# A change to a kernel

A Trainium2 kernel in raw Bass. Each change is traced through the code before it is run; then its result is given, and at the end why.

## The inputs

The reference program's inputs, by name, type and shape:

~~~text
L0_attn_x: float32 [16, 512, 128]
L0_attn_Wq: float32 [128, 128]
L0_attn_Wk: float32 [128, 128]
L0_attn_Wv: float32 [128, 128]
L0_ffn_gate_w: float32 [128, 8]
L0_ffn_gate_b: float32 [8]
L0_ffn_w1: float32 [8, 128, 512]
L0_ffn_b1: float32 [8, 512]
L0_ffn_w2: float32 [8, 512, 128]
L0_ffn_b2: float32 [8, 128]
L1_attn_W_qkv: float32 [384, 128]
L1_ffn_router_W: float32 [128, 8]
L1_ffn_router_b: float32 [8]
L1_ffn_W1: float32 [8, 128, 512]
L1_ffn_b1: float32 [8, 512]
L1_ffn_W2: float32 [8, 512, 128]
L1_ffn_b2: float32 [8, 128]
~~~

## The kernel

This version passes the check below. Parts that the changes do not touch are left out, as marked.

~~~python
from contextlib import ExitStack
import concourse.bass as bass
from concourse import mybir
P = 128
ALU = mybir.AluOpType
ACT = mybir.ActivationFunctionType
AX = mybir.AxisListType
F32 = mybir.dt.float32
F16 = mybir.dt.float16
I32 = mybir.dt.int32
U32 = mybir.dt.uint32
RSQRT_SEED = 0x5F3759DF
def past(engine, sem, value):
    if not (isinstance(value, int) and value <= 0):
        engine.wait_ge(sem, value)
def in_pairs(engine, n, body, peeled=1):
    for b in range(2 * peeled):
        body(b, b // 2, b % 2)
    with engine.Fori(peeled, n // 2 - 1) as j:
        for p in range(2):
            body(2 * j + p, j, p)
    for p in range(2):
        body(n - 2 + p, n // 2 - 1, p)
def within(b, n):
    return not isinstance(b, int) or 0 <= b < n
def build(nc, x_d, wq_d, wk_d, wv_d, gate_w, gate_b, ew1, eb1, ew2, eb2, wqkv_d, router_w, router_b,
          fw1, fb1, fw2, fb2, out_d):
    NB, TB, D = x_d.shape
    E, _, FF = ew1.shape
    NH = 16
    DH = D // NH
    K = TB // P
    NT = NB * K
    NU = NB // 2
    NJ = NU // 2
    KU = 2 * K
    KH = K // 2
    C = FF // P
    TS = 2 * P
    MT = NT * P // TS + E - 1
# ... lines 41 to 44 left out
    MTP = MT + 1
    LN_EPS, L2_EPS, K_EPS = 1e-5, 1e-12, 1e-6
# ... lines 47 to 51 left out
    with ExitStack() as ctx:
        def sb(name, shape, dt):
            return ctx.enter_context(nc.sbuf_tensor(name, shape, dt))
        def sem(name):
            return ctx.enter_context(nc.semaphore(name))
# ... lines 57 to 62 left out
        b2 = sb("b2", [P, E, D], F32)
# ... lines 64 to 70 stand in the diff
        tile_no = sb("tile_no", [P, MTP], F32)
        xgt = sb("xgt", [P, RING, 2, TS], F16)
# ... lines 73 to 78 left out
        wqkv16 = sb("wqkv16", [P, 2, 3 * D], F16)
# ... lines 80 to 82 left out
        work = sb("work", [P, 2, KU * D], F32)
        stats = sb("stats", [P, 2, KU, 6], F32)
# ... lines 85 to 90 left out
        lg = sb("lg", [P, NT, E], F32)
        best = sb("best", [P, NT], F32)
        expert = sb("expert", [P, NT], F32)
        second = sb("second", [P, NT // 2], F32)
# ... lines 95 to 100 stand in the diff
        token = sb("token", [P, NT], U32)
# ... lines 102 to 105 left out
        prob = sb("prob", [P, 2, TB], F32)
        pt16 = sb("pt16", [P, 2, 2, K, P], F16)
        nmax = sb("nmax", [P, K], F32)
# ... lines 109 to 122 stand in the diff
        h16 = sb("h16", [P, 2, 2, C, TS], F16)
        y_sb = prob[:, :, :].rearrange("p a n -> p (a n)").rearrange("p (s t d) -> p s t d", t=2, d=D)
# ... lines 125 to 129 left out
        scratch = start_f32
# ... lines 131 to 134 left out
        bank = ctx.enter_context(nc.psum_tensor("bank", [P, 8, 512], F32))
        s_const = sem("s_const")
# ... lines 137 to 140 left out
        s_prep = sem("s_prep")
        s_prep_mm = sem("s_prep_mm")
        s_step = sem("s_step")
        s_slots = sem("s_slots")
        s_out = [sem(f"s_out{p}") for p in range(2)]
        NORM_STEPS = 5
        NEWTON = 3
# ... lines 148 to 163 stand in the diff
            i = b + 2 - l
            v = slots[:, i:i + 1, :] if isinstance(i, int) else slots[:, bass.ds(i, 1), :]
            return v.bitcast(F16).rearrange("p o (h n) -> p (o h) n", h=2)
        def att(l, b):
            i = b + 1 - l
            v = slots[:, i:i + 1, :] if isinstance(i, int) else slots[:, bass.ds(i, 1), :]
            return v.rearrange("p o (k d) -> p (o k) d", k=K)
# ... lines 171 to 197 left out
        def _(sp_):
# ... lines 199 to 236 left out
            def experts(l):
                def step(s):
# ... lines 239 to 241 left out
                    sp_.dma_start_transpose(xgt[:, r, :, :], src[:, 0:2 * D]).then_inc(L[l][f"ld{r}"], 16)
                    past(sp_, L[l][f"st{r}"], 32 * j)
# ... lines 244 to 249 stand in the diff
                    step(s)
                for r in range(RING):
                    sp_.wait_ge(L[l][f"st{r}"], 32 * len(range(r, MT, RING)))
# ... lines 253 to 275 left out
        def _(pool):
            g = nc.gpsimd
            g.memset(pad_rows, 0).then_inc(s_const, 1)
# ... lines 279 to 284 stand in the diff
            g.memset(v_one[:], 1.0).then_inc(s_const, 1)
            g.iota(from_last[:], [[-1, E]], base=E, channel_multiplier=0,
                   allow_small_or_imprecise_dtypes=True).then_inc(s_const, 1)
# ... lines 288 to 304 stand in the diff
                            pattern=[[DH, NH]], channel_multiplier=-1).then_inc(s_const, 1)
            g.tensor_copy(ident16[:], ident32[:]).then_inc(s_const, 1)
            g.tensor_copy(xn16[:, :, 2 * D:ROW].bitcast(U32), token[:].unsqueeze(2)).then_inc(s_const, 1)
            def weights_high(l, w1, w2):
                for e in range(E):
# ... lines 310 to 343 stand in the diff
                    past(pool, L[l][f"scat{t % 4}"], 16 * (t // 4))
                    g.indirect_dma_start(rows_d[l][:, :], bass.IndirectOffsetOnAxis(pos[:, t:t + 1], 0),
                                         xn16[:, t, :], None).then_inc(L[l][f"scat{t % 4}"], 16)
            def experts(l):
                S = L[l]
                for s in range(MT):
# ... lines 350 to 352 left out
                    for t in range(2):
                        g.indirect_dma_start(y_d[l][:, :], bass.IndirectOffsetOnAxis(ids[:, r, t:t + 1], 0),
                                             y_sb[:, s % 4, t, :], None, bounds_check=NT * P - 1,
                                             oob_is_err=False).then_inc(S[f"st{r}"], 16)
# ... lines 357 to 367 stand in the diff
        def _(act):
            a = nc.scalar
            def t_high(b, p):
                act.wait_ge(L[0]["t_mm"], b + 1)
                a.activation(t16[:, p, 0, :], bank[:, 7, :], ACT.Copy).then_inc(L[0]["t_hi"], 1)
            def v_high(b, p):
# ... lines 374 to 379 stand in the diff
                    act.wait_ge(*y_in(0, u))
                    a.activation(y_all[u], y_all[u], ACT.Silu, scale=2.0).then_inc(S["silu"], 1)
# ... lines 382 to 429 left out
                for p in range(2):
# ... lines 431 to 438 stand in the diff
                    act.wait_ge(S["rmax"], u + 1)
                    past(act, S["pt"], u - 1)
                    a.activation(prob[:, q % 2, :], bank[:, q, :], ACT.Exp, bias=nmax[:, q:q + 1],
                                 accum_out=rsum[:, q:q + 1]).then_inc(S["expd"], 1)
                def result(b, u, q):
                    if isinstance(u, int) and u == 0:
                        act.wait_ge(s_zeroed[0], 16)
                    act.wait_ge(S["rcp"], u + 1)
# ... lines 447 to 459 stand in the diff
                        u = K * b + q
# ... lines 461 to 467 stand in the diff
                            t_high(b + 1, 1 - p)
                        act.wait_ge(S["pt"], u + 1)
# ... lines 470 to 476 left out
                result(NB - 1, NT - 2, 2)
# ... lines 478 to 529 stand in the diff
                    for g in range(2):
                        act.wait_ge(S["up"], 2 * u + g + 1)
                        past(act, S["h_lo"], 2 * u - 1 + g)
                        for c in range(2):
                            n = 2 * g + c
                            a.activation(h32[:, g, c * TS:c * TS + TS],
                                         bank[:, 2 + 2 * (r % 2) + g, c * TS:c * TS + TS],
                                         ACT.Gelu if l == 0 else ACT.Relu,
                                         bias=b1[:, l, e, n:n + 1].rearrange("p o c -> p (o c)")).then_inc(S["h"], 1)
# ... lines 539 to 541 left out
                    a.activation(h16[:, r % 2, 0, 2:4, :].rearrange("p c n -> p (c n)"), h32[:, 1, :],
# ... lines 543 to 549 stand in the diff
                    e = step(u, u, e, u < TURN - 1)
# ... lines 551 to 576 left out
        def _(dve):
            v = nc.vector
            count = [0]
            def link(ins):
                count[0] += 1
                ins.then_inc(s_step, 1)
                dve.wait_ge(s_step, count[0])
            def pair(dst, src):
# ... lines 585 to 591 stand in the diff
                dve.wait_ge(s_prep_mm, 1)
# ... lines 593 to 600 left out
            def weights_low(l, e, w, slot, uses):
                one = slice(e, e + 1) if isinstance(e, int) else bass.ds(e, 1)
                t = (w1_16, w2_16[:].rearrange("p e h c d -> p e h (c d)"))[w][:, one, :, :]
                dve.wait_ge(L[l][f"w_in{slot}"], 16 * uses)
                v.tensor_tensor(t[:, :, 1, :], w_in[:, slot:slot + 1, :], t[:, :, 0, :], ALU.subtract).then_inc(
                    L[l]["w_lo"], 1)
            def t_low(b, p):
                dve.wait_ge(L[0]["t_hi"], b + 1)
                v.tensor_tensor(t16[:, p, 1, :], bank[:, 7, :], t16[:, p, 0, :], ALU.subtract).then_inc(L[0]["t_lo"], 1)
# ... lines 610 to 618 left out
                    v.tensor_tensor(y, y, unit_att(0, u), ALU.mult).then_inc(S["times_att"], 1)
                    dve.wait_ge(S["times_att"], u + 1)
                    v.tensor_tensor(x, x, y, ALU.add).then_inc(S["added"], 1)
# ... lines 622 to 635 left out
                    v.tensor_tensor(between, of[:, :, 1], of[:, :, 4], ALU.subtract).then_inc(S["norm_step"], 1)
                    v.tensor_tensor(within_halves, of[:, :, 2], of[:, :, 5], ALU.add).then_inc(S["norm_step"], 1)
                    v.tensor_tensor(nw_a[:], of[:, :, 1], of[:, :, 4], ALU.add).then_inc(S["norm_step"], 1)
# ... lines 639 to 664 left out
                        v.tensor_tensor(w, y, y, ALU.mult).then_inc(S["newton"], 1)
# ... lines 666 to 688 left out
                        v.tensor_copy(hl[:, :, 0, :], xnf[:, p, :, :]).then_inc(S["hi"], 1)
                    dve.wait_ge(S["hi"], u + 1)
                    v.tensor_tensor(hl[:, :, 1, :], xnf[:, p, :, :], hl[:, :, 0, :], ALU.subtract).then_inc(S["lo"], 1)
# ... lines 692 to 731 left out
            def choose(l, half):
# ... lines 733 to 751 left out
                def hot():
                    if l == 0:
                        link(v.tensor_tensor(chosen, chosen, second[:], ALU.min))
                    if l == 1:
                        v.tensor_tensor(values, values, spread(top_value), ALU.subtract).then_inc(S["under_top"], 1)
                    v.tensor_tensor(one, spread(chosen), from_last_of_all, ALU.is_equal).then_inc(S["onehot"], 1)
                def begin():
                    dve.wait_ge(S["lg"], NU // 2 * (half + 1))
                    top_mask()
                    first_of(chosen)
                def rest():
                    first_of(second[:])
                if l == 0:
                    return begin, exclude, top_mask, rest, hot
# ... lines 766 to 781 stand in the diff
                def expert_counts():
                    ends = inc_v[:, :, NT - 1]
                    link(v.memset(start, 0.0))
                    link(v.tensor_copy(start[:, 1:E], ends[:, 0:E - 1]))
                    link(v.tensor_tensor(n, ends, start, ALU.subtract))
                    link(v.tensor_scalar(smalli[:, 0, :], n, float(TS - 1), None, ALU.add))
                    link(v.tensor_scalar(smalli[:, 1, :], smalli[:, 0, :], TS.bit_length() - 1, None,
                                         ALU.arith_shift_right))
                def expert_tiles():
                    link(v.tensor_copy(nt, smalli[:, 1, :]))
# ... lines 792 to 827 stand in the diff
                    dve.wait_ge(S["score"], u + 1)
                    past(dve, S["expd"], u - 3)
                    v.tensor_reduce(nmax[:, q:q + 1], bank[:, q, :], AX.X, ALU.max, negate=True).then_inc(S["rmax"], 1)
                begin, exclude, top_mask, rest, hot = choose(0, 0)
# ... lines 832 to 868 left out
                            dve.wait_ge(L[0]["w_hi"], 16 * 2 * E)
# ... lines 870 to 946 stand in the diff
                    hi, lo = (h16[:, r % 2, n, :, :].rearrange("p (g c) n -> p g (c n)", g=2) for n in range(2))
# ... lines 948 to 1002 left out
        def _(pe):
            def product(out, left, right, start=True, stop=True):
                pe.matmul(out, left(0), right(0), start=start, stop=False)
                pe.matmul(out, left(0), right(1), start=False, stop=False)
# ... lines 1007 to 1013 stand in the diff
            m.then_inc(s_prep_mm, 1)
            pe.transpose(bank[:, 7, 0:2 * E * C], b1_rows[:], ident32[0:2 * E * C, 0:2 * E * C]).then_inc(s_prep_mm, 1)
# ... lines 1016 to 1034 left out
            def norm_stage(l):
# ... lines 1036 to 1056 left out
                def body(j):
                    if l == 0 and j == NJ - 2:
                        t_of(0)
                    if l == 0 and j == NJ - 1:
# ... lines 1061 to 1067 stand in the diff
                        turn(2 * j + p, p)
                for j in range(NJ):
                    body(j)
                for p in range(2):
                    if l == 0:
# ... lines 1073 to 1083 stand in the diff
                    pe.wait_ge(S["expd"], u + 1)
# ... lines 1085 to 1097 left out
                def rank_of(b, left):
                    pe.wait_ge(S["onehot"], 2)
                    pe.wait_ge(S["v_lo"], b + 2)
                    pe.matmul(bank[:, 7, :], left[:], onehot[:].rearrange("p t e -> p (t e)"), start=True, stop=True
                              ).then_inc(S["rank"], 1)
                pe.wait_ge(S["xts"], NU)
                pe.wait_ge(S["lg"], NU)
                def body(b, j, p):
                    for q in range(K):
                        u = K * b + q
                        if q == 0 and within(b + 1, NB):
                            t_of(b + 1)
                        if within(u + 2, NT):
                            if q < 2:
                                scores(b, u + 2, q + 2, p)
                            else:
                                scores(b + 1, u + 2, q - 2, 1 - p)
                        turn(u, q)
                        if q == 2 and within(b + 1, NB):
                            v_of(b + 1)
# ... lines 1118 to 1171 stand in the diff
                    pe.wait_ge(S[f"ld{r % RING}"], 32 * (2 * j + r // RING + 1))
# ... lines 1173 to 1187 left out
                def step(s, j, r, before, e, more):
# ... lines 1189 to 1193 left out
                        down(s - 1, r - 1, before)
                    return e, following
                pe.wait_ge(S["routed"], 4)
                pe.wait_ge(S["w_lo"], 2 * E)
                before, e = None, expert_of(pe, 0)
                for s in range(TURN):
                    before, e = step(s, 0, s, before, e, s < TURN - 1)
                with pe.Fori(1, MT // TURN) as j:
# ... lines 1202 to 1233 left out
~~~

## The check

Each version is built for the chip and then run in the instruction-level simulator with its race detector on. The run must end, and the outputs must be finite and agree with the reference within bounds. A version can fail by a data race, a semaphore race, a deadlock, NaN or inf, wrong values, a read of memory that it has not written, or a refusal by the build. The simulator fills memory that was never written with NaN and refuses most reads of bytes that still belong to an earlier tile. The race detector takes semaphore waits and drains, with what follows from them, as order. Queue order serves between TensorE's matmuls and transposes, except in the row-tile case below; on another engine it does not order a compute instruction's write after an earlier compute instruction's read, whatever the distance. It also counts as data races, when nothing orders them, two engines on one PSUM bank and 32-partition quadrant, reads included; two matmuls from different row tiles of one tiling mode into one bank and quadrant; and two Pool instructions in which different Q7 cores both read or both write the same 16 partitions, the cores being counted from each operand's start partition. A wait on an engine's compute instruction covers its earlier compute instructions. Most reads of SBUF or PSUM bytes last written under another tensor's name are refused, padding included.

## Change 1, to the kernel above

~~~diff
--- before.py
+++ after.py
@@ -64,7 +64,7 @@
         ident16 = sb("ident16", [P, P], F16)
         ident32 = sb("ident32", [P, P], F32)
         ones16 = sb("ones16", [P, P], F16)
-        before16 = sb("before16", [P, P], F16)
+        below16 = sb("below16", [P, P], F16)
         headmask = sb("headmask", [P, P], F32)
         headcol = sb("headcol", [P, NH], F32)
         from_last = sb("from_last", [P, E], F32)
@@ -95,6 +95,7 @@
         gate = sb("gate", [P, NT], F32)
         onehot = sb("onehot", [P, NT, E], F16)
         small = sb("small", [P, 8, E], F32)
+        marks = sb("marks", [P, MTP * E + MTP], F32)
         smalli = sb("smalli", [P, 2, E], I32)
         tile_expert = sb("tile_expert", [P, MTP], I32)
         pos = sb("pos", [P, NT], U32)
@@ -109,14 +110,12 @@
         rsum = sb("rsum", [P, K], F32)
         rden = sb("rden", [P, K], F32)
         qk_n = tv[:, :].rearrange("p (b k n) -> p b k n", b=2, k=K)
-        sq = prob[:, :, :].rearrange("p a (k n) -> p a k n", k=KH)
+        sq = prob[:, :, :].rearrange("p a (k n) -> p (a k) n", k=KH)
         sp = work[:, :, :].rearrange("p b (k n) -> p b k n", k=K)
         v_one = sb("v_one", [P, 2, K, D + 2], F32)
         q_t = pt16[:, 0, :, :, :].rearrange("p b k n -> p (b k n)").bitcast(F32)
         kvs = sb("kvs", [P, D + NH], F32)
-        ks = sb("ks", [P, 1], F32)
-        ss = sb("ss", [P, 2, 3, KH * 2 * NH], F32)
-        half30 = sb("half30", [P, 1], F32)
+        ss = sb("ss", [P, 3, K * 2 * NH], F32)
         rdn = sb("rdn", [P, K, NH], F32)
         h32 = pt16[:, :, :, :, :].rearrange("p a b k n -> p (a b k n)").bitcast(F32).rearrange(
             "p (a n) -> p a n", a=2)
@@ -148,16 +147,16 @@
         BESIDE = 3
         assert 2 * BESIDE + E == NB - 2
         NAMES = ["w_in0", "w_in1", "w_hi", "w_lo",
-                 "stats", "norm_step", "r0", "newton", "rstd", "xn", "hi", "lo", "xt", "xts", "logits", "lg", "onehot", "routed", "rank",
+                 "stats", "norm_step", "newton", "rstd", "xn", "hi", "lo", "xt", "xts", "logits", "lg", "onehot", "routed", "rank",
                  "scat0", "scat1", "scat2", "scat3",
                  "up", "h", "h_hi", "h_hi_v", "h_lo", "down", "y_v"
                  ] + [f"{n}{r}" for n in ("ld", "st") for r in range(RING)]
-        ONLY = [["t_mm", "t_hi", "t_lo", "v_mm", "v_hi", "v_lo", "score", "rmax", "expd", "rcp", "pt", "pt_hi",
+        ONLY = [["r0", "t_mm", "t_hi", "t_lo", "v_mm", "v_hi", "v_lo", "score", "rmax", "expd", "rcp", "pt", "pt_hi",
                  "pt_lo", "pv", "att"],
-                ["silu", "times_att", "added", "under_top", "gate_e", "delta"]]
+                ["silu", "times_att", "added", "under_top", "gate_e"]]
         L = [{n: sem(f"{n}_{l}") for n in NAMES + ONLY[l]} for l in range(2)]
-        LIN = {n: sem(f"lin_{n}") for n in ["qkv", "sq_v", "step", "rstep", "rdn", "r0", "qn", "exp", "sp", "kv", "qt", "kvs",
-                                            "qts", "out", "att"]}
+        LIN = {n: sem(f"lin_{n}") for n in ["qk", "v", "sq", "v_one", "norm2", "r0", "newton", "qn", "exp", "sp", "kv", "qt",
+                                            "kvs", "qts", "out", "rdn", "att"]}
         Y_IN = [sem(f"y_in{n}") for n in range(len(LOADS))]
         FIN = {n: sem(f"fin_{n}") for n in ["silu", "times_att", "added"]}
         def xnt(l, b):
@@ -244,6 +243,7 @@
                     sp_.dma_start(ids[:, r, :].unsqueeze(2),
                                   src[:, 2 * D:ROW].bitcast(U32).rearrange("(t p) n -> p t n", p=P),
                                   allow_slow_non_contiguous=True).then_inc(L[l][f"ld{r}"], 16)
+                sp_.wait_ge(L[l]["routed"], 4)
                 for i in range(4):
                     sp_.wait_ge(L[l][f"scat{i}"], 16 * NT // 4)
                 for s in range(MT):
@@ -279,6 +279,7 @@
             pool.wait_ge(s_const, 1)
             g.memset(pad_rows[:, :, D:D + 1], NT * P).then_inc(s_const, 1)
             g.memset(ones16[:], 1.0).then_inc(s_const, 1)
+            g.memset(below16[:], -1.0).then_inc(s_const, 1)
             g.memset(ident32[:], 0.0).then_inc(s_const, 1)
             g.memset(headmask[:], KV_SCALE).then_inc(s_const, 1)
             g.memset(headcol[:], 1.0).then_inc(s_const, 1)
@@ -288,17 +289,17 @@
             g.iota(tile_no[:], [[1, MTP]], base=0, channel_multiplier=0,
                    allow_small_or_imprecise_dtypes=True).then_inc(s_const, 1)
             g.iota(token[:].bitcast(I32), [[TB, NB], [1, K]], base=0, channel_multiplier=K).then_inc(s_const, 1)
-            pool.wait_ge(s_const, 10)
+            pool.wait_ge(s_const, 11)
             g.affine_select(out=ident32[:], in_=ident32[:], compare_op=ALU.not_equal, fill=1.0, base=0,
                             pattern=[[-1, P]], channel_multiplier=1).then_inc(s_const, 1)
-            g.affine_select(out=before16[:], in_=ones16[:], compare_op=ALU.is_gt, fill=0.0, base=0,
-                            pattern=[[1, P]], channel_multiplier=-1).then_inc(s_const, 1)
+            g.affine_select(out=below16[:], in_=below16[:], compare_op=ALU.is_ge, fill=0.0, base=0,
+                            pattern=[[-1, P]], channel_multiplier=1).then_inc(s_const, 1)
             hm = headmask[:, :].rearrange("p (h d) -> p h d", h=NH)
             g.affine_select(out=hm, in_=hm, compare_op=ALU.is_ge, fill=0.0, base=0,
                             pattern=[[-DH, NH], [0, DH]], channel_multiplier=1).then_inc(s_const, 1)
             g.affine_select(out=headcol[:], in_=headcol[:], compare_op=ALU.is_ge, fill=0.0, base=0,
                             pattern=[[-DH, NH]], channel_multiplier=1).then_inc(s_const, 1)
-            pool.wait_ge(s_const, 14)
+            pool.wait_ge(s_const, 15)
             g.affine_select(out=hm, in_=hm, compare_op=ALU.is_ge, fill=0.0, base=DH - 1,
                             pattern=[[DH, NH], [0, DH]], channel_multiplier=-1).then_inc(s_const, 1)
             g.affine_select(out=headcol[:], in_=headcol[:], compare_op=ALU.is_ge, fill=0.0, base=DH - 1,
@@ -310,34 +311,31 @@
                     g.dma_start(w1_16[:, e, 0, :], w1[e]).then_inc(L[l]["w_hi"], 16)
                     g.dma_start(w2_16[:, e, 0, :, :], w2[e].rearrange("(c p) d -> p c d", p=P)).then_inc(
                         L[l]["w_hi"], 16)
-            def slots_of_first_layer():
+            def token_slots(l):
                 tot, incl, rank = (scratch[:, n * NT * E:(n + 1) * NT * E] for n in range(3))
                 inc_v = incl.rearrange("p (e t) -> p e t", e=E)
                 te = incl.rearrange("p (e t) -> p t e", e=E)
                 tt = tot.rearrange("p (t e) -> p t e", e=E)
                 delta = small[:, 4, :]
-                pool.wait_ge(L[0]["routed"], 3)
-                g.tensor_tensor(incl, incl, tot, ALU.subtract).then_inc(s_slots, 1)
-                pool.wait_ge(s_slots, 1)
+                done = 7 * l
+                pool.wait_ge(L[l]["routed"], 3)
                 g.tensor_tensor(inc_v, inc_v, delta.unsqueeze(2).to_broadcast([P, E, NT]), ALU.add).then_inc(s_slots, 1)
-                pool.wait_ge(s_slots, 2)
+                pool.wait_ge(s_slots, done + 1)
                 g.tensor_tensor(tt, te, rank.rearrange("p (t e) -> p t e", e=E), ALU.add).then_inc(s_slots, 1)
-                pool.wait_ge(s_slots, 3)
+                pool.wait_ge(s_slots, done + 2)
                 g.tensor_tensor(tt, tt, onehot[:], ALU.mult).then_inc(s_slots, 1)
-                pool.wait_ge(s_slots, 4)
+                pool.wait_ge(s_slots, done + 3)
                 g.tensor_tensor(tt[:, :, 0:4], tt[:, :, 0:4], tt[:, :, 4:8], ALU.add).then_inc(s_slots, 1)
-                pool.wait_ge(s_slots, 5)
+                pool.wait_ge(s_slots, done + 4)
                 g.tensor_tensor(tt[:, :, 0:2], tt[:, :, 0:2], tt[:, :, 2:4], ALU.add).then_inc(s_slots, 1)
-                pool.wait_ge(s_slots, 6)
+                pool.wait_ge(s_slots, done + 5)
                 g.tensor_tensor(tt[:, :, 0:1], tt[:, :, 0:1], tt[:, :, 1:2], ALU.add).then_inc(s_slots, 1)
-                pool.wait_ge(s_slots, 7)
+                pool.wait_ge(s_slots, done + 6)
                 g.tensor_copy(pos[:].unsqueeze(2), tt[:, :, 0:1]).then_inc(s_slots, 1)
-                pool.wait_ge(s_slots, 8)
+                pool.wait_ge(s_slots, done + 7)
             def scatter(l):
-                if l == 1:
-                    pool.wait_ge(L[1]["routed"], 3)
                 pool.wait_ge(s_zeroed[l], 16)
-                pool.wait_ge(s_const, 18)
+                pool.wait_ge(s_const, 19)
                 pool.wait_ge(L[l]["hi"], NU)
                 pool.wait_ge(L[l]["lo"], NU)
                 for t in range(NT):
@@ -357,11 +355,12 @@
             for u in range(NU):
                 pool.wait_ge(s_x[u], 16)
             weights_high(0, ew1, ew2)
-            slots_of_first_layer()
+            token_slots(0)
             scatter(0)
             experts(0)
             pool.wait_ge(L[1]["added"], NU)
             weights_high(1, fw1, fw2)
+            token_slots(1)
             scatter(1)
             experts(1)
         @block.scalar
@@ -374,6 +373,14 @@
                 act.wait_ge(L[0]["v_mm"], b + 1)
                 a.activation(v16[:, p, 0, :, :], bank[:, 7, :].rearrange("p (k d) -> p k d", k=K),
                              ACT.Copy).then_inc(L[0]["v_hi"], 1)
+            def counts(l, n):
+                S = L[l]
+                act.wait_ge(S["rank"], n)
+                if n == 1:
+                    a.activation(scratch[:, 2 * NT * E:3 * NT * E], bank[:, 7, :], ACT.Copy).then_inc(S["routed"], 1)
+                else:
+                    a.activation(scratch[:, 0:NT * E].rearrange("p (e t) -> p t e", e=E),
+                                 bank[:, 7 - l, :].rearrange("p (t e) -> p t e", e=E), ACT.Copy).then_inc(S["routed"], 1)
             def norm_stage(l):
                 S = L[l]
                 def silu_of(u):
@@ -431,8 +438,6 @@
                     to_sbuf(NU - 2 + p, p)
                 if l == 1:
                     nc.scalar.preload_act_table_set("natural_log_exp_and_others")
-                    act.wait_ge(S["under_top"], 2)
-                    a.activation(lg[:], lg[:], ACT.Exp).then_inc(S["gate_e"], 1)
             def attention():
                 S = L[0]
                 def softmax_exp(u, q):
@@ -447,13 +452,6 @@
                     act.wait_ge(S["pv"], u + 1)
                     a.activation(att(0, b)[:, q, :], bank[:, 6, 0:D], ACT.Copy,
                                  scale=rden[:, q:q + 1]).then_inc(S["att"], 1)
-                def counts(n):
-                    act.wait_ge(S["rank"], n)
-                    if n == 1:
-                        a.activation(scratch[:, 2 * NT * E:3 * NT * E], bank[:, 7, :], ACT.Copy).then_inc(S["routed"], 1)
-                    else:
-                        a.activation(scratch[:, 0:NT * E].rearrange("p (e t) -> p t e", e=E),
-                                     bank[:, 7, :].rearrange("p (t e) -> p t e", e=E), ACT.Copy).then_inc(S["routed"], 1)
                 softmax_exp(0, 0)
                 def body(b, j, p):
                     for q in range(K):
@@ -461,7 +459,7 @@
                         if within(u - 2, NT):
                             result(b if q >= 2 else b - 1, u - 2, (q + 2) % K)
                         if isinstance(b, int) and b in (2, 3) and q == 0:
-                            counts(b - 1)
+                            counts(0, b - 1)
                         if within(u + 1, NT):
                             softmax_exp(u + 1, (q + 1) % K)
                         if q == 0 and within(b + 1, NB):
@@ -478,52 +476,55 @@
                 result(NB - 1, NT - 1, 3)
             def linear_attention():
                 S = LIN
-                def front(b, i, p):
-                    h = 2 * b + i
-                    act.wait_ge(S["qkv"], h + 1)
-                    qkv = bank[:, KH * i:KH * i + KH, :]
-                    past(act, S["step"], 4 * (h - 2) + 1)
-                    a.activation(sq[:, i, :, :], qkv[:, :, 0:2 * D], ACT.Square).then_inc(S["sq_v"], 1)
-                    past(act, S["kv"], b - 1)
-                    a.activation(v_one[:, p, KH * i:KH * i + KH, 0:D], qkv[:, :, 2 * D:3 * D],
-                                 ACT.Copy).then_inc(S["sq_v"], 1)
-                def inv_norm(b, i):
-                    h = 2 * b + i
-                    r = ss[:, i, 1, :]
-                    act.wait_ge(S["step"], 4 * h + 2)
-                    a.activation(r, ss[:, i, 0, :], ACT.Ln, scale=2.0 ** 30).then_inc(S["r0"], 1)
-                    act.wait_ge(S["r0"], 3 * h + 1)
-                    a.activation(r, r, ACT.Exp, scale=-0.5, bias=half30[:, 0:1]).then_inc(S["r0"], 1)
-                    act.wait_ge(S["r0"], 3 * h + 2)
-                    a.activation(ss[:, i, 2, :], r, ACT.Square).then_inc(S["r0"], 1)
-                def softplus(b, i, p):
-                    h = 2 * b + i
-                    act.wait_ge(S["qn"], h + 1)
-                    x = qk_n[:, p, KH * i:KH * i + KH, :]
-                    a.activation(x, x, ACT.Exp).then_inc(S["exp"], 1)
-                    act.wait_ge(S["exp"], h + 1)
-                    a.activation(sp[:, p, KH * i:KH * i + KH, :], x, ACT.Ln, bias=1.0).then_inc(S["sp"], 1)
+                def squares(b, p):
+                    act.wait_ge(S["qk"], b + 1)
+                    past(act, S["norm2"], 2 * b - 1)
+                    a.activation(sq, bank[:, 2 * p:2 * p + 2, :].rearrange("p a (k n) -> p (a k) n", k=KH),
+                                 ACT.Square).then_inc(S["sq"], 1)
+                def inv_norm(b):
+                    r = ss[:, 1, :]
+                    act.wait_ge(S["norm2"], 2 * b + 2)
+                    a.activation(r, ss[:, 0, :], ACT.Ln, scale=2.0 ** 30).then_inc(S["r0"], 1)
+                    act.wait_ge(S["r0"], 2 * b + 1)
+                    a.activation(r, r, ACT.Exp, scale=-0.5).then_inc(S["r0"], 1)
+                def softplus(b, p):
+                    act.wait_ge(S["qn"], b + 1)
+                    past(act, S["qt"], b - 1)
+                    x = qk_n[:, p, :, :]
+                    a.activation(x, x, ACT.Exp, scale=2.0 ** 15).then_inc(S["exp"], 1)
+                    act.wait_ge(S["exp"], b + 1)
+                    a.activation(sp[:, p, :, :], x, ACT.Ln, bias=1.0).then_inc(S["sp"], 1)
                 def q_out(b):
                     act.wait_ge(S["qt"], b + 1)
                     past(act, S["out"], b)
-                    a.activation(q_t[:, :], bank[:, 5, :], ACT.Copy).then_inc(S["qts"], 1)
+                    a.activation(q_t[:, :], bank[:, 6, :], ACT.Copy).then_inc(S["qts"], 1)
+                def values(b, p):
+                    act.wait_ge(S["v"], b + 1)
+                    past(act, S["kv"], b - 1)
+                    a.activation(v_one[:, p, :, 0:D], bank[:, 4, :].rearrange("p (k d) -> p k d", k=K),
+                                 ACT.Copy).then_inc(S["v_one"], 1)
                 def body(b, j, p):
-                    for i in range(2):
-                        if within(b, NB):
-                            inv_norm(b, i)
-                        if i == 0 and within(b, NB):
-                            front(b, 1, p)
-                        if i == 1 and within(b + 1, NB):
-                            front(b + 1, 0, 1 - p)
-                        if i == 0 and within(b - 1, NB):
-                            softplus(b - 1, 1, 1 - p)
-                        if i == 1 and within(b, NB):
-                            softplus(b, 0, p)
-                        if i == 1 and within(b - 1, NB):
-                            q_out(b - 1)
-                front(0, 0, 0)
+                    if within(b + 1, NB):
+                        squares(b + 1, 1 - p)
+                    if isinstance(b, int) and b == 0:
+                        counts(1, 1)
+                        counts(1, 2)
+                    if within(b - 1, NB):
+                        softplus(b - 1, 1 - p)
+                    if within(b - 2, NB):
+                        q_out(b - 2)
+                    if within(b, NB):
+                        values(b, p)
+                    if within(b + 1, NB):
+                        inv_norm(b + 1)
+                    if isinstance(b, int) and b == 1:
+                        act.wait_ge(L[1]["under_top"], 2)
+                        a.activation(lg[:], lg[:], ACT.Exp).then_inc(L[1]["gate_e"], 1)
+                squares(0, 0)
+                inv_norm(0)
                 in_pairs(act, NB, body)
                 body(NB, 0, 0)
+                body(NB + 1, 0, 1)
             def experts(l):
                 S = L[l]
                 def step(u, r, e, more):
@@ -543,7 +544,7 @@
                                  ACT.Copy).then_inc(S["h_hi"], 1)
                     return following
                 nc.scalar.preload_act_table_set("gelu_and_others" if l == 0 else "silu_and_others")
-                act.wait_ge(s_prep, 7)
+                act.wait_ge(s_prep, 6)
                 act.wait_ge(S["routed"], 4)
                 e = expert_of(act, 0)
                 for u in range(TURN):
@@ -585,7 +586,6 @@
                 link(v.tensor_copy(dst[:, 0], src))
                 v.tensor_tensor(dst[:, 1], src, dst[:, 0], ALU.subtract).then_inc(s_prep, 1)
             def small_weights():
-                v.memset(half30[:], 15.0 * 0.6931471805599453).then_inc(s_prep, 1)
                 dve.wait_ge(s_small, 16 * 10)
                 for l in range(2):
                     pair(rw16[:, l], rw32[:, l, :])
@@ -766,16 +766,10 @@
                 return begin, hot
             def routing(l):
                 S = L[l]
-                tot, incl, rank = (scratch[:, n * NT * E:(n + 1) * NT * E] for n in range(3))
-                marks = work[:, 0, 0:MTP * E + MTP] if l == 0 else scratch[:, NT * E:NT * E + MTP * E + MTP]
+                tot, incl = (scratch[:, n * NT * E:(n + 1) * NT * E] for n in range(2))
                 cmp, summed = marks[:, 0:MTP * E].rearrange("p (t e) -> p t e", e=E), marks[:, MTP * E:]
                 inc_v = incl.rearrange("p (e t) -> p e t", e=E)
                 start, n, nt, tc, delta = (small[:, i, :] for i in range(5))
-                def counts():
-                    dve.wait_ge(S["rank"], 1)
-                    v.tensor_copy(tot.rearrange("p (e t) -> p t e", e=E),
-                                  bank[:, 5, :].rearrange("p (t e) -> p t e", e=E)).then_inc(S["routed"], 1)
-                    v.tensor_copy(rank, bank[:, 6, :]).then_inc(S["routed"], 1)
                 def expert_starts():
                     dve.wait_ge(S["routed"], 2)
                     link(v.tensor_tensor_scan(incl, tot, tot, 0.0, ALU.add, ALU.max))
@@ -792,36 +786,14 @@
                     link(v.tensor_tensor_scan(tc, nt, nt, 0.0, ALU.add, ALU.max))
                     link(v.tensor_tensor(delta, tc, nt, ALU.subtract))
                     v.scalar_tensor_tensor(out=delta, in0=delta, scalar=float(TS), in1=start, op0=ALU.mult,
-                                           op1=ALU.subtract).then_inc(*((S["routed"], 1) if l == 0 else (S["delta"], 1)))
-                te = incl.rearrange("p (e t) -> p t e", e=E)
-                tt = tot.rearrange("p (t e) -> p t e", e=E)
-                def all_slots():
-                    dve.wait_ge(S["delta"], 1)
-                    link(v.tensor_tensor(incl, incl, tot, ALU.subtract))
-                    link(v.tensor_tensor(inc_v, inc_v, delta.unsqueeze(2).to_broadcast([P, E, NT]), ALU.add))
-                    link(v.tensor_tensor(tt, te, rank.rearrange("p (t e) -> p t e", e=E), ALU.add))
-                    link(v.tensor_tensor(tt, tt, onehot[:], ALU.mult))
-                    with nc.allow_low_precision(reason="whole numbers below 2^24, summed in float32"):
-                        v.tensor_reduce(pos[:], tt, AX.X, ALU.add).then_inc(S["routed"], 1)
+                                           op1=ALU.subtract).then_inc(S["routed"], 1)
                 def tile_marks():
                     link(v.tensor_tensor(cmp, tile_no[:].unsqueeze(2).to_broadcast([P, MTP, E]),
                                          tc.unsqueeze(1).to_broadcast([P, MTP, E]), ALU.is_ge))
                 def tile_experts():
                     link(v.tensor_reduce(summed, cmp, AX.X, ALU.add))
                     v.tensor_scalar(tile_expert[:], summed, float(E - 1), None, ALU.min).then_inc(S["routed"], 1)
-                    if l == 1:
-                        dve.wait_ge(S["gate_e"], 1)
-                        link(v.tensor_reduce(gate[:], lg[:], AX.X, ALU.add))
-                        link(v.reciprocal(gate[:], gate[:]))
-                if l == 0:
-                    return expert_starts, expert_counts, expert_tiles, tile_marks, tile_experts
-                def starts():
-                    expert_starts()
-                    expert_counts()
-                def tile_numbers():
-                    tile_marks()
-                    tile_experts()
-                return counts, starts, expert_tiles, all_slots, tile_numbers
+                return expert_starts, expert_counts, expert_tiles, tile_marks, tile_experts
             def attention():
                 S = L[0]
                 def row_max(u, q):
@@ -870,77 +842,74 @@
                 in_pairs(dve, NB, body, peeled=BESIDE)
             def linear_attention():
                 S = LIN
-                st = S["step"]
-                def front(b, i):
-                    h = 2 * b + i
-                    dve.wait_ge(S["sq_v"], 2 * h + 1)
-                    norm2 = ss[:, i, 0, :]
-                    v.tensor_reduce(norm2.rearrange("p (k h) -> p k h", k=KH),
-                                    sq[:, i, :, :].rearrange("p k (h d) -> p k h d", d=DH), AX.X, ALU.add
-                                    ).then_inc(st, 1)
-                    dve.wait_ge(st, 4 * h + 1)
-                    v.tensor_scalar(norm2, norm2, L2_EPS * L2_EPS, None, ALU.max).then_inc(st, 1)
-                def normalise(b, i, p):
-                    h = 2 * b + i
-                    norm2, r, w = (ss[:, i, n, :] for n in range(3))
-                    dve.wait_ge(S["r0"], 3 * h + 3)
-                    v.scalar_tensor_tensor(out=w, in0=w, scalar=-0.5, in1=norm2, op0=ALU.mult,
-                                           op1=ALU.mult).then_inc(st, 1)
-                    dve.wait_ge(st, 4 * h + 3)
-                    v.scalar_tensor_tensor(out=r, in0=w, scalar=1.5, in1=r, op0=ALU.add, op1=ALU.mult).then_inc(st, 1)
-                    dve.wait_ge(st, 4 * h + 4)
-                    dve.wait_ge(S["sq_v"], 2 * h + 2)
-                    both = slice(KH * i, KH * i + KH)
-                    v.tensor_tensor(qk_n[:, p, both, :].rearrange("p k (h d) -> p k h d", d=DH),
-                                    bank[:, both, 0:2 * D].rearrange("p k (h d) -> p k h d", d=DH),
-                                    r.rearrange("p (k h) -> p k h", k=KH).unsqueeze(3).to_broadcast(
-                                        [P, KH, 2 * NH, DH]), ALU.mult).then_inc(S["qn"], 1)
+                norm2, r, w = (ss[:, n, :] for n in range(3))
+                def norms(b):
+                    dve.wait_ge(S["sq"], b + 1)
+                    past(dve, S["r0"], 2 * b)
+                    v.tensor_reduce(norm2.rearrange("p (k h) -> p k h", k=K),
+                                    sq.rearrange("p k (h d) -> p k h d", d=DH), AX.X, ALU.add).then_inc(S["norm2"], 1)
+                    dve.wait_ge(S["norm2"], 2 * b + 1)
+                    v.tensor_scalar(norm2, norm2, L2_EPS * L2_EPS, None, ALU.max).then_inc(S["norm2"], 1)
+                def normalise(b, p):
+                    nw = S["newton"]
+                    dve.wait_ge(S["r0"], 2 * b + 2)
+                    v.tensor_tensor(w, norm2, r, ALU.mult).then_inc(nw, 1)
+                    dve.wait_ge(nw, 3 * b + 1)
+                    v.scalar_tensor_tensor(out=w, in0=w, scalar=-(2.0 ** 29), in1=r, op0=ALU.mult,
+                                           op1=ALU.mult).then_inc(nw, 1)
+                    dve.wait_ge(nw, 3 * b + 2)
+                    v.scalar_tensor_tensor(out=r, in0=w, scalar=1.5, in1=r, op0=ALU.add, op1=ALU.mult).then_inc(nw, 1)
+                    dve.wait_ge(nw, 3 * b + 3)
+                    past(dve, S["sp"], b - 1)
+                    v.tensor_tensor(qk_n[:, p, :, :].rearrange("p k (h d) -> p (k h) d", d=DH),
+                                    bank[:, 2 * p:2 * p + 2, :].rearrange("p a (k d) -> p (a k) d", d=DH),
+                                    r.unsqueeze(2).to_broadcast([P, K * 2 * NH, DH]), ALU.mult).then_inc(S["qn"], 1)
                 def state(b):
                     dve.wait_ge(S["kv"], b + 1)
-                    rs = S["rstep"]
-                    v.tensor_scalar(ks[:], bank[:, 4, D:D + 1], K_EPS, None, ALU.add).then_inc(rs, 1)
-                    v.tensor_tensor(kvs[:, 0:D], bank[:, 4, 0:D], headmask[:], ALU.mult).then_inc(rs, 1)
-                    dve.wait_ge(rs, 2 * b + 2)
-                    v.tensor_scalar(kvs[:, D:D + NH], headcol[:], ks[:, 0:1], None, ALU.mult).then_inc(S["kvs"], 1)
+                    past(dve, S["out"], b)
+                    v.tensor_tensor(kvs[:, 0:D], bank[:, 5, 0:D], headmask[:], ALU.mult)
+                    v.scalar_tensor_tensor(out=kvs[:, D:D + NH], in0=bank[:, 5, D:D + 1].to_broadcast([P, NH]),
+                                           scalar=K_EPS, in1=headcol[:], op0=ALU.add, op1=ALU.mult).then_inc(S["kvs"], 1)
                 def result(b):
                     dve.wait_ge(S["out"], b + 1)
-                    rd = S["rdn"]
-                    o = bank[:, 6:8, 0:2 * (D + NH)].rearrange("p a (k n) -> p a k n", k=2)
-                    v.reciprocal(rdn[:, :, :].rearrange("p (a k) h -> p a k h", a=2), o[:, :, :, D:D + NH]).then_inc(rd, 1)
-                    dve.wait_ge(rd, b + 1)
-                    dst = att(1, b)
+                    v.reciprocal(rdn[:, :, :].rearrange("p k h -> p (k h)"), bank[:, 5, 2 * D:2 * D + K * NH]
+                                 ).then_inc(S["rdn"], 1)
+                    dve.wait_ge(S["rdn"], b + 1)
                     if isinstance(b, int) and b == 0:
                         dve.wait_ge(s_zeroed[1], 16)
-                    for i in range(2):
-                        both = slice(2 * i, 2 * i + 2)
-                        ins = v.tensor_tensor(dst[:, both, :].rearrange("p k (h d) -> p k h d", d=DH),
-                                              o[:, i, :, 0:D].rearrange("p k (h d) -> p k h d", d=DH),
-                                              rdn[:, both, :].unsqueeze(3).to_broadcast([P, 2, NH, DH]), ALU.mult)
-                    ins.then_inc(S["att"], 1)
+                    v.tensor_tensor(att(1, b).rearrange("p k (h d) -> p (k h) d", d=DH),
+                                    bank[:, 7, :].rearrange("p (k d) -> p k d", d=DH),
+                                    rdn[:, :, :].rearrange("p k h -> p (k h)").unsqueeze(2).to_broadcast([P, K * NH, DH]),
+                                    ALU.mult).then_inc(S["att"], 1)
                 def body(b, j, p):
-                    for i in range(2):
-                        if within(b - 2, NB):
-                            (state, result)[i](b - 2)
-                        if within(b, NB):
-                            normalise(b, i, p)
-                        if i == 0 and within(b, NB):
-                            front(b, 1)
-                        if i == 1 and within(b + 1, NB):
-                            front(b + 1, 0)
-                        if i == 1 and within(b, NB):
-                            weights_low(1, j, p, p, j + 1)
-                        if isinstance(b, int) and b == 0:
-                            stages[2 * i]()
-                            stages[2 * i + 1]()
+                    if within(b, NB):
+                        normalise(b, p)
+                    if isinstance(b, int) and b == 0:
+                        starts()
+                    if within(b + 1, NB):
+                        norms(b + 1)
+                    if within(b - 2, NB):
+                        state(b - 2)
+                    if within(b - 3, NB):
+                        result(b - 3)
+                    if isinstance(b, int) and b in beside:
+                        for part in beside[b]:
+                            part()
+                    if within(b, NB):
+                        weights_low(1, j, p, p, j + 1)
                 dve.wait_ge(L[1]["w_hi"], 16 * 2 * E)
-                counts, *stages = routing(1)
-                for part in choose(1, 1):
-                    part()
-                counts()
-                front(0, 0)
-                in_pairs(dve, NB, body)
-                body(NB, 0, 0)
-                body(NB + 1, 0, 1)
+                begin, hot = choose(1, 1)
+                starts, expert_counts, expert_tiles, tile_marks, tile_experts = routing(1)
+                beside = {0: (expert_counts, expert_tiles), 2: (tile_marks,), 3: (tile_experts,)}
+                begin()
+                norms(0)
+                hot()
+                in_pairs(dve, NB, body, peeled=2)
+                for b in range(NB, NB + 3):
+                    body(b, 0, b % 2)
+                dve.wait_ge(L[1]["gate_e"], 1)
+                link(v.tensor_reduce(gate[:], lg[:], AX.X, ALU.add))
+                link(v.reciprocal(gate[:], gate[:]))
             def experts(l):
                 S = L[l]
                 def hidden(u, r):
@@ -1007,7 +976,7 @@
                 return pe.matmul(out, left(1), right(0), start=False, stop=stop)
             pe.wait_ge(s_small, 16 * 10)
             pe.matmul(bank[:, 4, 0:D], wsmall[:, 0, :], wsmall[:, 1, :], start=True, stop=True).then_inc(s_prep_mm, 1)
-            pe.wait_ge(s_const, 17)
+            pe.wait_ge(s_const, 18)
             pe.transpose(bank[:, 5, 0:D], wsmall[:, 2, :], ident32[:]).then_inc(s_prep_mm, 1)
             for i in range(3):
                 m = pe.transpose(bank[:, 6, i * D:i * D + D], wsmall[:, 3 + i, :], ident32[:])
@@ -1061,7 +1030,7 @@
                         v_of(0)
                     if within(j - 1, NJ):
                         if l == 0 and j == 1:
-                            pe.wait_ge(s_prep, 7)
+                            pe.wait_ge(s_prep, 6)
                         for p in range(2):
                             logits(2 * j - 2 + p, p)
                     for p in range(2):
@@ -1073,11 +1042,29 @@
                         pe.wait_ge(S["xts"], NU - 1)
                         scores(0, p, p, 0)
                     logits(NU - 2 + p, p)
-            def ranks(l):
-                pe.wait_ge(L[l]["onehot"], 2)
-                oh = onehot[:].rearrange("p t e -> p (t e)")
-                pe.matmul(bank[:, 6, :], before16[:], oh, start=True, stop=True)
-                pe.matmul(bank[:, 5, :], ones16[:], oh, start=True, stop=True).then_inc(L[l]["rank"], 1)
+                    if l == 1:
+                        qk_of(p, p)
+                if l == 1:
+                    pe.wait_ge(S["lg"], NU - 1)
+                    values_of(0)
+                    pe.wait_ge(S["onehot"], 2)
+                    oh = onehot[:].rearrange("p t e -> p (t e)")
+                    pe.matmul(bank[:, 7, :], below16[:], oh, start=True, stop=True).then_inc(S["rank"], 1)
+                    pe.matmul(bank[:, 6, :], ones16[:], oh, start=True, stop=True).then_inc(S["rank"], 1)
+            def qk_of(b, p):
+                past(pe, LIN["qn"], b - 1)
+                x = xnt(1, b)
+                for k in range(K):
+                    m = product(bank[:, 2 * p + k // KH, k % KH * 2 * D:k % KH * 2 * D + 2 * D],
+                                lambda h: x[:, h, k * P:k * P + P], lambda h: wqkv16[:, h, 0:2 * D])
+                m.then_inc(LIN["qk"], 1)
+            def values_of(b):
+                past(pe, LIN["v_one"], b)
+                x = xnt(1, b)
+                for k in range(K):
+                    m = product(bank[:, 4, k * D:k * D + D], lambda h: x[:, h, k * P:k * P + P],
+                                lambda h: wqkv16[:, h, 2 * D:3 * D])
+                m.then_inc(LIN["v"], 1)
             def attention():
                 S = L[0]
                 def turn(u, q):
@@ -1118,54 +1105,47 @@
                         if within(u - 1, NT):
                             weigh(u - 1, (q + 3) % K, p if q else 1 - p)
                         if isinstance(b, int) and b in (1, 2) and q == K - 1:
-                            rank_of(b, (before16, ones16)[b - 1])
+                            rank_of(b, (below16, ones16)[b - 1])
                 in_pairs(pe, NB, body, peeled=2)
                 weigh(NT - 1, K - 1, 1)
             def linear_attention():
                 S = LIN
-                def qkv(b, i):
-                    past(pe, S["qn"], 2 * b + i - 1)
-                    x = xnt(1, b)
-                    for k in range(KH * i, KH * i + KH):
-                        m = product(bank[:, k, 0:3 * D], lambda h: x[:, h, k * P:k * P + P],
-                                    lambda h: wqkv16[:, h, :])
-                    m.then_inc(S["qkv"], 1)
                 def state(b, p):
-                    pe.wait_ge(S["sp"], 2 * b + 2)
+                    pe.wait_ge(S["sp"], b + 1)
+                    pe.wait_ge(S["v_one"], b + 1)
                     past(pe, S["kvs"], b)
                     for k in range(K):
-                        m = pe.matmul(bank[:, 4, 0:D + 2], sp[:, p, k, D:2 * D], v_one[:, p, k, :],
+                        m = pe.matmul(bank[:, 5, 0:D + 2], sp[:, p, k, D:2 * D], v_one[:, p, k, :],
                                       start=k == 0, stop=k == K - 1)
                     m.then_inc(S["kv"], 1)
                     past(pe, S["qts"], b)
                     for k in range(K):
-                        m = pe.transpose(bank[:, 5, k * P:k * P + P], sp[:, p, k, 0:D], ident32[:])
+                        m = pe.transpose(bank[:, 6, k * P:k * P + P], sp[:, p, k, 0:D], ident32[:])
                     m.then_inc(S["qt"], 1)
                 def read(b):
                     pe.wait_ge(S["kvs"], b + 1)
                     pe.wait_ge(S["qts"], b + 1)
                     past(pe, S["att"], b)
                     for k in range(K):
-                        n = (k % 2) * (D + NH)
-                        m = pe.matmul(bank[:, 6 + k // 2, n:n + D + NH], q_t[:, k * P:k * P + P], kvs[:],
+                        q = q_t[:, k * P:k * P + P]
+                        pe.matmul(bank[:, 7, k * D:k * D + D], q, kvs[:, 0:D], start=True, stop=True)
+                        m = pe.matmul(bank[:, 5, 2 * D + k * NH:2 * D + k * NH + NH], q, kvs[:, D:D + NH],
                                       start=True, stop=True)
                     m.then_inc(S["out"], 1)
                 def body(b, j, p):
-                    for i in range(2):
-                        if i == 0 and within(b, NB):
-                            qkv(b, 1)
-                        if i == 1 and within(b + 1, NB):
-                            qkv(b + 1, 0)
-                        if i == 0 and within(b - 2, NB):
-                            read(b - 2)
-                        if i == 1 and within(b - 1, NB):
-                            state(b - 1, 1 - p)
-                qkv(0, 0)
-                ranks(1)
-                pe.wait_ge(L[1]["routed"], 2)
+                    if within(b - 3, NB):
+                        read(b - 3)
+                    if within(b - 2, NB):
+                        if isinstance(b, int) and b == 2:
+                            pe.wait_ge(L[1]["routed"], 2)
+                        state(b - 2, p)
+                    if within(b + 2, NB):
+                        qk_of(b + 2, p)
+                    if within(b + 1, NB):
+                        values_of(b + 1)
                 in_pairs(pe, NB, body, peeled=2)
-                body(NB, 0, 0)
-                body(NB + 1, 0, 1)
+                for b in range(NB, NB + 3):
+                    body(b, 0, b % 2)
             def experts(l):
                 S = L[l]
                 def up(s, j, r, e):
~~~

### Trace

**1. Hunks in order.**
- `before16` becomes `below16`. A new SBUF buffer `marks` is added.
- `sq` becomes [P,4,256]. `ss` loses its half axis. `ks` and `half30` go.
- `r0` moves to layer 0 only, `delta` goes, and the `LIN` list is renewed.
- SP: `wait_ge(L[l]["routed"], 4)` is added before the `scat` waits.
- Pool: one more memset, `s_const` waits +1, `token_slots(l)` for both layers with 7 `s_slots` steps each.
- ACT: `counts(l, n)` is shared. Linear attention becomes `squares`, `inv_norm`, `softplus`, `q_out`, `values`.
- `s_prep` 7 becomes 6 on ACT and PE.
- DVE: routing loses `counts` and `all_slots`. Linear attention is per block.
- PE: QK in banks 0-3, values 4, state 5, q transpose 6, output 7, denominators in bank 5 columns 256:320. Ranks move to banks 7 and 6.

**2. Constants.** `2 * BESIDE + E == NB - 2` with E = 8 gives NB = 16. K = 4, D = 128, NT = 64, MT = 39, MTP = 40. `marks` takes 360 floats, small growth.

**3. `s_const`.** Two `pad_rows` memsets, `ones16`, `below16`, `ident32`, `headmask`, `headcol`, `v_one`, `from_last`, `tile_no`, `token` make 11. Four selects give 15, two more 17, two copies 19. The waits 11, 15, 18 and 19 agree.

**4. `s_prep`.** The removed `half30` memset carried one increment, so 6 follows. Hidden waits cannot be judged.

**5. Slot arithmetic.** `below16[p,i]` is -1 where p >= i, so the product is the count of p < i minus the tile total. The inclusive scan plus this equals the old exclusive scan plus rank, so dropping the subtraction is right. The seven pool steps wait on `done + 1` to `done + 7`, with `done` 0 and 7. Pool overwrites `tot` only after `routed` 3, which follows the DVE scan.

**6. Numerics.** r = exp(-0.5 ln(2^30 n)) is 2^-15/sqrt(n). The correction uses -(2^29)·n·r² = -0.5, and `scale=2.0 ** 15` restores the size.

**7. Single-buffered `ss`.** Could `inv_norm(b+1)` overwrite `r` while `normalise(b)` still reads it? ACT waits `norm2` 2b+4, from `norms(b+1)`, queued on DVE after `normalise(b)`; the wait covers earlier DVE work. `norms(b+1)` overwrites `norm2` after `r0` 2b+2 and after DVE's own `newton` waits. For `w`, `dve.wait_ge(nw, 3 * b + 3)` precedes the next write.

**8. Banks 0-4.** `qk_of(b+2)` waits `qn` b+1, later than both `squares(b)` and `normalise(b)`. DVE reads only after `r0`, so ACT and DVE are ordered on the bank. `values_of(b+1)` waits `v_one` b+1, after ACT's copy. The initial hand-over from the norm stage has its bank lines left out.

**9. Loop trips.**
- PE body(0) runs `qk_of(2)` at `qn` 1 and `values_of(1)` at `v_one` 1.
- Body(2) runs `state(0)` after `routed` 2.
- Body(3) runs `read(0)` then `state(1)`.
- In a middle trip b, `read(b-3)` needs `kvs` b-2 and `qts` b-2, both from DVE and ACT bodies b-1, and `att` b-3, also from DVE body b-1. `state(b-2)` needs `sp` b-1, from ACT body b-1.
- ACT's `q_out(b-2)` needs PE `state(b-2)` in PE body b.
- The last trips end with `read(15)` in PE body(18) and `result(15)` in DVE body(18).

No wait points forward, so no cycle appears. Symbolic trips run b = 2..13 on ACT and 4..13 on PE and DVE, where all indices are in range.

**10. Bank 5 inside the loop.** Can PE `state(b+1)` hit bank 5 while DVE's reciprocal in `result(b)` reads it? PE issues `read(b)`, then `state(b+1)`, with no wait on `rdn`. On DVE, body(b+3) calls `state(b+1)` before `result(b)`, and that waits `kv` b+2, after PE's last bank 5 write of `state(b+1)`. The next writer, `read(b+1)`, waits `att` b+1. The denominators survive: a first matmul clears bits over the bank and not data, as the Trainium skill's PSUM page states, and `state` writes only columns 0:130.

**11. New DVE operands.** `kvs` comes from one PSUM and one SBUF input per op, which that engine allows. The unsignalled first op is covered by the second's `kvs`. `past(dve, S["out"], b)` guards `kvs` reuse.

**12. Bank 7 and ranks.** `counts(1,1)` reads bank 7 and `counts(1,2)` bank 6 (`7 - l`). PE waits `routed` 2 in body(2) before reusing either.

**13. After the loop: bank 5 again.** The layer 1 experts use `bank[:, 2 + 2 * (r % 2) + g, ...]`, so u = 0 takes banks 2, 3 and u = 1 takes 4, 5. What orders `result(15)`'s read of bank 5 before the second `up`?
- PE's last loop instruction is `read(15)`, raising `out` to 16. It waited `att` 15, which covers only `result(14)`.
- DVE's last call is `result(15)`: `dve.wait_ge(S["out"], b + 1)`, then `v.reciprocal(..., bank[:, 5, 2 * D:2 * D + K * NH])`.
- PE meanwhile waits `routed` 4 (DVE body 3) and `w_lo` 16. The sixteenth `weights_low` is at the end of DVE body(15); `result(15)` is three bodies later, so neither covers it.
- `ld` comes from SP, after `routed` 4 and `scat`; Pool scatters after slots, `hi` and `lo`. None depends on `result(15)`.
- `down(s - 1, ...)` would bring DVE's `h_lo`, but the visible tail of `step` and `before = None` at s = 0 put down(0) in step 1; its placement after up(1) is in part left out.

The removed version read its final results from banks 6 and 7. Bank 5 was then read only by ACT, and PE waited `qts` for that; so banks 2-5 were all clear when `up` began. The change moved the denominators into bank 5 without a matching wait.

**14. Could a hidden line close it?** Part of `up` after the `ld` wait is left out. A bank-reuse wait on `h` at u = 1 would look two tiles back, before any tile. Even a wait on ACT's first tile would not cover DVE's `result(15)`, since ACT's printed waits are `routed`, `s_prep`, `up` and `h_lo`, and at u = 0 `past` drops the `h_lo` wait (its values are -1 and 0). SP's left-out lines before the layer 1 loads could matter only if they waited on the attention result.

**15. Other places.** Bank 7's last read by `result(15)` precedes DVE's hidden-layer work in its queue, so anything PE does after `h_lo` is covered. `gate` is now computed at the end of DVE linear attention after `gate_e` 1, raised in ACT body(1).

**16. Weighing.** The arithmetic, loop trips and semaphore counts hold. The one unordered pair is DVE's final reciprocal from bank 5 against PE's second expert tile writing banks 4 and 5: the same bank and quadrants, with columns that likely overlap. It does not depend on timing for a detector that follows waits. The forecast is a data race, with hidden waits in `up` the remaining doubt.

Verdict before the run: it fails with a data race (chance of passing: 17 in 100).

### Result

The version failed with a data race.

~~~text
PsumBankConflict: PSUM bank conflict (core 0): PE WRITE(bank) and the earlier DVE READ(bank) both use PSUM bank 5, partitions 0-31, and nothing orders them: the earlier instruction is DVE instruction #942 and engine PE is only synchronized with DVE instructions through #941.
Prior Instruction I-7052 : DVE Reciprocal wait:S[lin_out]>=16 out=[dt.float32@rdn_set:[[64, 128], [1, 64]]] in=[dt.float32@bank_set+2816:[[4096, 128], [1, 64]]]  update:S[lin_rdn]++1
Current Instruction I-13411 :  PE Matmult out=[dt.float32@bank_set+2560:[[4096, 128], [1, 256]]] in=[dt.float16@xgt_set+512:[[3072, 128], [1, 256]], dt.float16@w1_16_set:R[PE_tmp_13409][[8192, 128], [1, 128]]] start_tensor_calc=True stop_tensor_calc=False tile_size=(128, 128) tile_position=(0, 0) 
~~~

## Trying a fix

Step 13 found this fault. `I-7052` is DVE's `v.reciprocal` in `result(15)`, after `lin_out` 16. `I-13411` is PE's later write of bank 5. The repair must make PE wait for that last result; `att` at `NB` also covers its bank 7 read.

~~~diff
--- before.py
+++ after.py
@@ -1147,4 +1147,5 @@
                 for b in range(NB, NB + 3):
                     body(b, 0, b % 2)
+                pe.wait_ge(S["att"], NB)
             def experts(l):
                 S = L[l]
~~~

`att` rises once per block, so it reaches `NB` only after `result(15)`, and waiting for it covers the earlier reciprocal. DVE needs only `out` 16 from PE there, which `read(15)` has already raised, so no cycle arises. Banks 0 to 4 and 6 are released by waits that `state(15)` and `read(15)` already make or by earlier DVE work. What remains is a second fault in the later expert or final stages, partly in left-out lines. Chance of passing: 87 in 100.

The patched version passed the check.

The pass confirms that the wait on `att` for `NB` orders `result(15)` before the expert writes, and the check finds no second fault; nothing ran on a chip. The patch cures the fault and keeps the new bank layout. It gives up the overlap of `result(15)` with the first tile's `up`, in banks 2 and 3, where the second tile is the first to reuse bank 5.

## Why change 1 failed

The rule is the check's: a read and a write by two engines in one PSUM bank and quadrant need order even at disjoint columns, and the Trainium skill's PSUM page agrees. In the kernel before the change the final results lay in banks 6 and 7, and bank 5 was cleared by `qts` and `routed`. By the skill, an actual overlap on a chip raises a collision error, and the colliding read mostly gets wrong data; how often the two would overlap was not measured.

The trace in hindsight. Step 13 decided it. One statement there is false: "Bank 5 was then read only by ACT". The removed `counts` on DVE also read `bank[:, 5, :]`, cleared by PE's `routed` 2 wait. Step 16's "columns that likely overlap" holds for the tile as a whole: ACT's read of `bank[:, 2 + 2 * (r % 2) + g, c * TS:c * TS + TS]` shows that it fills columns 0:512 of bank 5. The reported write alone covers columns 0:256 and the read 256:320, so that pair is disjoint. The failing run settles the doubt of steps 13 and 14, which rested partly on left-out lines of `up` and `step`: none of them orders this pair. Step 4 and the norm-stage hand-over in step 8 rested on left-out lines too; the patched version's pass shows no fault there.

To carry over. When a change moves a result into another PSUM bank, follow the last trip past the loop: find the next stage's first access by another engine to that bank and quadrant, and name the wait that covers the last access before it, disjoint columns included.
